# Start-up of the fused attention and MoE layer: constant and weight loads put on separate semaphores, start-up waits moved to first use, and the first normalisations rescheduled

A Trainium2 kernel in raw Bass, reviewed for correctness before it was run.

## The reference

~~~python
import numpy as np
import jax
import jax.numpy as jnp
def _softmax(x, axis=-1):
    return jax.nn.softmax(x, axis=axis)
def _gelu(x):
    return jax.nn.gelu(x, approximate=True)
def _silu(x):
    return jax.nn.silu(x)
def _sigmoid(x):
    return jax.nn.sigmoid(x)
def _layernorm(x, axis=-1, eps=1e-05):
    m = jnp.mean(x, axis=axis, keepdims=True)
    v = jnp.var(x, axis=axis, keepdims=True)
    return (x - m) / jnp.sqrt(v + eps)
def _scatter_add(tgt, idx, src, axis=0):
    return tgt.at[idx].add(src)
def _segment_sum(src, seg, n):
    return jax.ops.segment_sum(src, seg, n)
kernel_name = 'mk_seq_preln_d1_jaxref_r8_8e1583'
def setup_inputs(seed: int=0):
    np.random.seed(seed)
    _w = jnp.asarray
    def _L0_attn_setup():
        import jax, jax.numpy as jnp
        import numpy as np
        import math
        D_MODEL = 128
        N_HEADS = 16
        HEAD_DIM = D_MODEL // N_HEADS
        def rotary_embedding(dim, seq_len):
            inv_freq = 1.0 / 10000.0 ** (jnp.arange(0, dim, 2, dtype=jnp.float32) / dim)
            t = jnp.arange(seq_len, dtype=jnp.float32)
            freqs = t[:, None] * inv_freq[None, :]
            return jnp.concatenate((freqs, freqs), axis=-1)
        def apply_rope(x, rope):
            x1 = x[..., ::2]
            x2 = x[..., 1::2]
            ang = rope[..., ::2]
            c, s = (jnp.cos(ang), jnp.sin(ang))
            o1 = x1 * c - x2 * s
            o2 = x1 * s + x2 * c
            return jnp.stack((o1, o2), axis=-1).reshape(x.shape)
        key = jax.random.key(seed)
        ks = jax.random.split(key, 9)
        d = D_MODEL
        sc = 1.0 / math.sqrt(d)
        return {'x': jax.random.normal(ks[0], (2, 256, d), dtype=jnp.float32), 'Wq': jax.random.normal(ks[1], (d, d), dtype=jnp.float32) * sc, 'bq': jax.random.normal(ks[2], (d,), dtype=jnp.float32) * 0.02, 'Wk': jax.random.normal(ks[3], (d, d), dtype=jnp.float32) * sc, 'bk': jax.random.normal(ks[4], (d,), dtype=jnp.float32) * 0.02, 'Wv': jax.random.normal(ks[5], (d, d), dtype=jnp.float32) * sc, 'bv': jax.random.normal(ks[6], (d,), dtype=jnp.float32) * 0.02, 'Wo': jax.random.normal(ks[7], (d, d), dtype=jnp.float32) * sc, 'bo': jax.random.normal(ks[8], (d,), dtype=jnp.float32) * 0.02}
    _L0_attn_in = _L0_attn_setup()
    def _L0_ffn_setup():
        import jax, jax.numpy as jnp
        import numpy as np
        D_MODEL, FF_DIM = (128, 256)
        N_SHARED, N_ROUTED, TOP_K = (1, 8, 2)
        BATCH, SEQ = (2, 256)
        key = jax.random.key(seed)
        ks = jax.random.split(key, 8)
        init = lambda k, shape: jax.random.normal(k, shape, jnp.float32) * 0.02
        x = jax.random.normal(ks[0], (BATCH, SEQ, D_MODEL), jnp.float32)
        Wg = init(ks[1], (D_MODEL, N_ROUTED))
        Ws1 = init(ks[2], (D_MODEL, FF_DIM))
        Ws3 = init(ks[3], (D_MODEL, FF_DIM))
        Ws2 = init(ks[4], (FF_DIM, D_MODEL))
        We1 = init(ks[5], (N_ROUTED, D_MODEL, FF_DIM))
        We3 = init(ks[6], (N_ROUTED, D_MODEL, FF_DIM))
        We2 = init(ks[7], (N_ROUTED, FF_DIM, D_MODEL))
        return {'x': x, 'Wg': Wg, 'Ws1': Ws1, 'Ws3': Ws3, 'Ws2': Ws2, 'We1': We1, 'We3': We3, 'We2': We2}
    _L0_ffn_in = _L0_ffn_setup()
    _d = {'L0_attn_x': _L0_attn_in['x'], 'L0_attn_Wq': _L0_attn_in['Wq'], 'L0_attn_bq': _L0_attn_in['bq'], 'L0_attn_Wk': _L0_attn_in['Wk'], 'L0_attn_bk': _L0_attn_in['bk'], 'L0_attn_Wv': _L0_attn_in['Wv'], 'L0_attn_bv': _L0_attn_in['bv'], 'L0_attn_Wo': _L0_attn_in['Wo'], 'L0_attn_bo': _L0_attn_in['bo'], 'L0_ffn_Wg': _L0_ffn_in['Wg'], 'L0_ffn_Ws1': _L0_ffn_in['Ws1'], 'L0_ffn_Ws3': _L0_ffn_in['Ws3'], 'L0_ffn_Ws2': _L0_ffn_in['Ws2'], 'L0_ffn_We1': _L0_ffn_in['We1'], 'L0_ffn_We3': _L0_ffn_in['We3'], 'L0_ffn_We2': _L0_ffn_in['We2']}
    _x0 = _d['L0_attn_x']
    _d['L0_attn_x'] = jax.random.normal(jax.random.fold_in(jax.random.key(seed), 1), (16, 256, 128), dtype=_x0.dtype)
    del _x0
    return _d
def reference(L0_attn_x, L0_attn_Wq, L0_attn_bq, L0_attn_Wk, L0_attn_bk, L0_attn_Wv, L0_attn_bv, L0_attn_Wo, L0_attn_bo, L0_ffn_Wg, L0_ffn_Ws1, L0_ffn_Ws3, L0_ffn_Ws2, L0_ffn_We1, L0_ffn_We3, L0_ffn_We2):
    def _L0_attn_ref(x, Wq, bq, Wk, bk, Wv, bv, Wo, bo):
        import jax, jax.numpy as jnp
        import numpy as np
        import math
        D_MODEL = 128
        N_HEADS = 16
        HEAD_DIM = D_MODEL // N_HEADS
        def rotary_embedding(dim, seq_len):
            inv_freq = 1.0 / 10000.0 ** (jnp.arange(0, dim, 2, dtype=jnp.float32) / dim)
            t = jnp.arange(seq_len, dtype=jnp.float32)
            freqs = t[:, None] * inv_freq[None, :]
            return jnp.concatenate((freqs, freqs), axis=-1)
        def apply_rope(x, rope):
            x1 = x[..., ::2]
            x2 = x[..., 1::2]
            ang = rope[..., ::2]
            c, s = (jnp.cos(ang), jnp.sin(ang))
            o1 = x1 * c - x2 * s
            o2 = x1 * s + x2 * c
            return jnp.stack((o1, o2), axis=-1).reshape(x.shape)
        B, S, d = x.shape
        H, Dh = (N_HEADS, HEAD_DIM)
        q = (x @ Wq + bq).reshape(B, S, H, Dh).transpose(0, 2, 1, 3)
        k = (x @ Wk + bk).reshape(B, S, H, Dh).transpose(0, 2, 1, 3)
        v = (x @ Wv + bv).reshape(B, S, H, Dh).transpose(0, 2, 1, 3)
        rope = rotary_embedding(Dh, S)
        q = apply_rope(q, rope)
        k = apply_rope(k, rope)
        scores = jnp.einsum('bhqd,bhkd->bhqk', q, k) / math.sqrt(Dh)
        attn = jax.nn.softmax(scores, axis=-1)
        out = jnp.einsum('bhqk,bhkd->bhqd', attn, v)
        out = out.transpose(0, 2, 1, 3).reshape(B, S, d)
        return out @ Wo + bo
    def _L0_ffn_ref(x, Wg, Ws1, Ws3, Ws2, We1, We3, We2):
        import jax, jax.numpy as jnp
        import numpy as np
        D_MODEL, FF_DIM = (128, 256)
        N_SHARED, N_ROUTED, TOP_K = (1, 8, 2)
        BATCH, SEQ = (2, 256)
        B, S, d = x.shape
        E = Wg.shape[1]
        xf = x.reshape(-1, d)
        T = xf.shape[0]
        gates = jax.nn.sigmoid(xf @ Wg)
        vals, idx = jax.lax.top_k(gates, TOP_K)
        vals = vals / vals.sum(axis=-1, keepdims=True)
        w = jnp.zeros((T, E), x.dtype).at[jnp.arange(T)[:, None], idx].add(vals)
        shared = jax.nn.silu(xf @ Ws1) * (xf @ Ws3) @ Ws2
        h = jax.nn.silu(jnp.einsum('td,edf->tef', xf, We1)) * jnp.einsum('td,edf->tef', xf, We3)
        routed = jnp.einsum('tef,efd,te->td', h, We2, w)
        out = (shared + routed) / (N_SHARED + TOP_K)
        return out.reshape(B, S, d)
    x = L0_attn_x
    x = x + _L0_attn_ref(_layernorm(x, axis=-1), L0_attn_Wq, L0_attn_bq, L0_attn_Wk, L0_attn_bk, L0_attn_Wv, L0_attn_bv, L0_attn_Wo, L0_attn_bo)
    x = x + _L0_ffn_ref(_layernorm(x, axis=-1), L0_ffn_Wg, L0_ffn_Ws1, L0_ffn_Ws3, L0_ffn_Ws2, L0_ffn_We1, L0_ffn_We3, L0_ffn_We2)
    return x
_drawn_inputs = setup_inputs
def setup_inputs(seed=0):
    import zlib
    import numpy as np
    out = dict(_drawn_inputs(seed))
    spreads = {}
    factors = {'L0_attn_bq': 8.0,
     'L0_attn_bk': 8.0,
     'L0_attn_bo': 2.721,
     'L0_ffn_Wg': 8.0,
     'L0_ffn_Ws1': 8.0,
     'L0_ffn_Ws3': 8.0,
     'L0_ffn_Ws2': 8.0,
     'L0_ffn_We1': 8.0,
     'L0_ffn_We3': 8.0,
     'L0_ffn_We2': 8.0}
    for name, (base, spread) in spreads.items():
        noise = np.random.default_rng([zlib.crc32(name.encode()), seed]).standard_normal(out[name].shape)
        drawn = base * np.exp(spread * noise) if base else spread * noise
        out[name] = jnp.asarray(drawn.astype(out[name].dtype))
    for name, factor in factors.items():
        out[name] = (out[name] * factor).astype(out[name].dtype)
    return out
~~~

## The kernel before

This version passed the check below.

Parts that the change does not touch are left out, as marked.

~~~python
from contextlib import ExitStack
import concourse.bass as bass
from concourse import mybir
ALU = mybir.AluOpType
ACT = mybir.ActivationFunctionType
AX = mybir.AxisListType
F32 = mybir.dt.float32
F32R = mybir.dt.float32r
P = 128
NB = 16
S = 256
D = 128
H = 16
DH = 8
G = 4
J = 4
TT = S // P
NT = NB * TT
F = 256
FH = F // P
NE = 8
NEX = NE + 1
CH = 512
NCH = NB * S // CH
CT = CH // P
KA = 96
KB = 104
NBUF = 3
SCALE = float(DH) ** -0.5
EPS = 1e-5
C_ROPE = 0
C_IDENT = C_ROPE + 2 * S
C_MASK = C_IDENT + P
C_ALL = C_MASK + J
def layer_kernel(nc, x, w_att, b_cols, bv, bo, Wg, w_up, w_down, const, out):
    with ExitStack() as ctx:
        def sb(name, shape, dt=F32):
            return ctx.enter_context(nc.sbuf_tensor(name, shape, dt))
        def sem(name):
            return ctx.enter_context(nc.semaphore(name))
        X = sb("X", [P, NT, D])
        cst = sb("cst", [P, C_ALL])
        wraw = sb("wraw", [P, 6, D])
        wg = sb("wg", [P, NE])
        bcol = sb("bcol", [P, 4])
        brow = sb("brow", [P, 2, D])
        stat = sb("stat", [P, TT, 6])
# ... lines 48 to 60 left out
        HL = sb("HL", [P, 2, 2, S], F32R)
        QK = sb("QK", [P, NBUF, 2, G, S], F32R)
        KZ = sb("KZ", [P, NBUF, G, J, S], F32R)
        VX = sb("VX", [P, NBUF, TT, H, 32])
        MX = sb("MX", [P, TT, H])
        MHL = sb("MHL", [P, TT, G, 2, J], F32R)
        MT = sb("MT", [32, S], F32R)
        PR = sb("PR", [P, 8, TT, S])
        UT = sb("UT", [P, G, S])
# ... lines 70 to 73 left out
        XH = sb("XH", [P, NB * S], F32R)
        XL = sb("XL", [P, NB * S], F32R)
        GE = sb("GE", [P, NT, NE])
        WHL = sb("WHL", [P, NT, 2, NE], F32R)
        WC = sb("WC", [P, CT, 2 * NE])
# ... lines 79 to 82 left out
        UPW, DNW = 2 * 2 * F, 2 * FH * D
        HIDW = 3 * 2 * CH
# ... lines 85 to 87 left out
            return kz_flat[:, at + l * 2 * F:at + (l + 1) * 2 * F]
        def dn_part(e, l):
            at = QK1 + e * DNW if e < NE else NE * P + CH
            return qk_flat[:, at + l * FH * D:at + (l + 1) * FH * D].rearrange("p (v d) -> p v d", v=FH)
        hid_part = kz_flat[:, 0:HIDW].rearrange("p (n l t) -> p n l t", n=3, l=2)
        SEL = qk_flat[0:2 * NE, 0:NE * P].rearrange("p (e m) -> p e m", e=NE)
        WT = qk_flat[0:2 * NE, NE * P:NE * P + CH]
        work = PR[:, :, :, :].rearrange("p n a t -> p n (a t)")
        silu, silw, hid, wrow = work[:, 0:2, :], work[:, 2:4, :], work[:, 4:6, :], work[:, 6:8, :]
        yT = UT[:, :, :].rearrange("p g t -> p (g t)")[:, 0:CH]
        vx_flat = VX[:, :, :, :, :].rearrange("p n a h c -> p (n a h c)")
        def routing_tiles(n):
            at = TT * H * 32
            four = [vx_flat[:, at + k * n * NE:at + (k + 1) * n * NE].rearrange("p (t e) -> p t e", t=n)
                    for k in range(4)]
            flat = vx_flat[:, at + 4 * n * NE:at + (4 + NE) * n * NE]
            return four + [flat.rearrange("p (t e j) -> p t e j", t=n, e=NE),
                           flat.rearrange("p (t k) -> p t k", t=n)]
        ps = ctx.enter_context(nc.psum_tensor("ps", [P, 8, 512], F32))
        SA, SB, PU, PM = 0, 2, 5, 6
        ld = sem("ld")
        wld = sem("wld")
        xld = [sem(f"xld{n}") for n in range(4)]
        setup_dve = sem("setup_dve")
        setup_pool = sem("setup_pool")
        ve1 = sem("ve1"); ve2 = sem("ve2"); st1 = sem("st1"); mv1 = sem("mv1"); rs1 = sem("rs1")
        st2 = sem("st2"); mvs2 = sem("mvs2"); rs2 = sem("rs2")
        xn_ok = sem("xn_ok")
        xn2_ok = sem("xn2_ok")
        xt_ok = sem("xt_ok")
        xnT_ok = sem("xnT_ok")
        q_ok = sem("q_ok"); k_ok = sem("k_ok"); v_ok = sem("v_ok")
        rq_ok = sem("rq_ok"); rk_ok = sem("rk_ok")
        vx_ok = sem("vx_ok")
        bo_ok = sem("bo_ok")
        rot_ok = sem("rot_ok"); hi_ok = sem("hi_ok"); lo_ok = sem("lo_ok")
        qk_ok = [sem(f"qk_ok{g}") for g in range(G)]
        kz_ok = sem("kz_ok")
        sa_ok = sem("sa_ok")
        mx_ok = sem("mx_ok")
        mh_ok = sem("mh_ok"); ml_ok = sem("ml_ok")
# ... lines 129 to 146 left out
        sel_ok = sem("sel_ok")
        rt = sem("rt")
        wc_ok = sem("wc_ok"); wt_t = sem("wt_t"); wt_ok = sem("wt_ok")
        wb_t = sem("wb_t"); wb_ok = sem("wb_ok")
        gu_ok = sem("gu_ok")
        si_ok = sem("si_ok")
        sw_ok = sem("sw_ok")
        h_ok = sem("h_ok"); hh_ok = sem("hh_ok"); hl_ok = sem("hl_ok")
        dn_ok = sem("dn_ok")
        yT_ok = sem("yT_ok"); y_t = sem("y_t"); y_ok = sem("y_ok")
        out_ok = sem("out_ok")
        HV = NEX * FH
        G0, U0, Y0, M0 = 0, 2, 4, 5
        rope = cst[:, C_ROPE:C_ROPE + 2 * S].rearrange("p (a t) -> p a t", a=2)
        ident = cst[:, C_IDENT:C_IDENT + P]
        def mask(j):
            return cst[:, C_MASK + j:C_MASK + j + 1]
        x_v = x.rearrange("b (a p) d -> p (b a) d", p=P)
        out_v = out.rearrange("b (a p) d -> p (b a) d", p=P)
        XLOADS = (0, 2, 4, 16, NT)
        NLD = 6
        STACKS = 3
        def wrow_bank(e):
            return M0 + (e % 2 if e < 3 else (e + 1) % 2)
        def tiles(b):
            return bass.ds(b * TT, TT)
        def stages(i):
            return (0 <= i + 2 < NB, 0 <= i + 1 < NB, 0 <= i < NB, 0 <= i - 1 < NB, 0 <= i - 2 < NB)
        def run(eng, iteration):
            first = NBUF
            turns = (NB - 3 - first) // NBUF
            for i in range(-2, first):
                iteration(i, i % NBUF, stages(i), i)
            with eng.Fori(first, first + (turns - 1) * NBUF + 1, NBUF) as base:
                for r in range(NBUF):
                    iteration(base + r, (first + r) % NBUF, (True,) * 5, first)
            for i in range(first + turns * NBUF, NB + 2):
                iteration(i, i % NBUF, stages(i), i)
        block = ctx.enter_context(nc.Block())
        @block.sync
        def _(sp):
            for n, (lo, hi) in enumerate(zip(XLOADS, XLOADS[1:])):
                sp.dma_start(X[:, lo:hi, :], x_v[:, lo:hi, :]).then_inc(xld[n], 16)
                if n == 0:
                    sp.dma_start(cst[:, :], const).then_inc(ld, 16)
                    sp.dma_start(wraw[:, :, :], w_att.rearrange("p (n d) -> p n d", n=6)).then_inc(ld, 16)
            sp.dma_start(wg[:, :], Wg).then_inc(ld, 16)
            sp.dma_start(bcol[:, :], b_cols).then_inc(ld, 16)
            for n, b in enumerate((bv, bo)):
                sp.dma_start(brow[:, n, :], b.rearrange("(o d) -> o d", o=1).broadcast_to([P, D])).then_inc(ld, 16)
            sp.dma_start(up_raw[:, :, :], w_up).then_inc(wld, 16)
            sp.dma_start(dn_raw[:, :, :, :], w_down).then_inc(wld, 16)
            def iteration(i, ph, has, _):
                front, _, scores, _, _ = has
                if scores:
                    sp.wait_ge(mts_ok, i + 1)
                    for g in range(G):
                        sp.dma_start(QK[KA:KB, ph, 0, g, :].bitcast(F32), MT[8 * g:8 * g + 8, :].bitcast(F32)).then_inc(sh_ok[g], 16)
                if front:
                    f, pf = i + 2, (ph + 2) % NBUF
                    sp.wait_ge(lo_ok, f + 1)
                    flat = HL[:, :, :, :].rearrange("p a b t -> p (a b) t")
                    for g in range(G):
                        for r, (q, k) in enumerate(((0, 2), (1, 2), (0, 3))):
                            sp.dma_start(QK[32 * r:32 * r + 32, pf, :, g, :].bitcast(F32),
                                         flat[32 * g:32 * g + 32, q:k + 1:k - q, :].bitcast(F32)).then_inc(qk_ok[g], 16)
            run(sp, iteration)
            def store(c):
                sp.wait_ge(y_ok, c + 1)
                sp.dma_start(out_v[:, bass.ds(c * CT, CT), :], X[:, bass.ds(c * CT, CT), :]).then_inc(out_ok, 16)
            with sp.Fori(0, NCH, 1) as c:
                store(c)
            sp.wait_ge(out_ok, 16 * NCH)
        @block.gpsimd
        def _(pool):
            pool.memset(VX[:, :, :, :, :], 0.0).then_inc(setup_pool, 1)
            pool.wait_ge(setup_pool, 1)
            pool.memset(VX[:, :, :, :, DH:DH + 1], 1.0).then_inc(setup_pool, 1)
            pool.wait_ge(setup_dve, NBUF + 1)
            def root(b, v, r, ready, done):
                pool.wait_ge(ready, b + 1)
                pool.tensor_tensor(r[:, :], v[:, :], halves[:, :], op=ALU.pow).then_inc(done, 1)
            root(0, veps, rstd, ve1, rs1)
            pool.wait_ge(ld, 16 * NLD)
            def split_weights(e):
                pool.tensor_scalar(up_part(e, 0), up_raw[:, e, :], 1.0, 1.0, ALU.mult, ALU.mult)
                pool.tensor_scalar(dn_part(e, 0), dn_raw[:, e, :, :], 1.0, 1.0, ALU.mult, ALU.mult).then_inc(wh_ok, 1)
                pool.wait_ge(wh_ok, e + 1)
                pool.tensor_tensor(up_part(e, 1), up_raw[:, e, :], up_part(e, 0).bitcast(F32), op=ALU.subtract)
                pool.tensor_tensor(dn_part(e, 1), dn_raw[:, e, :, :], dn_part(e, 0).bitcast(F32),
                                   op=ALU.subtract).then_inc(wl_ok, 1)
            def iteration(i, ph, has, _):
                front, _, _, _, gates = has
                if front:
                    f, pf = i + 2, (ph + 2) % NBUF
                    pool.wait_ge(xn_ok, f + 1)
                    pool.tensor_tensor(X[:, tiles(f), :], X[:, tiles(f), :],
                                       brow[:, 1:2, :].broadcast_to([P, TT, D]), op=ALU.add).then_inc(bo_ok, 1)
                    pool.wait_ge(rk_ok, f + 1)
                    pool.wait_ge(rq_ok, f + 1)
                    pool.tensor_tensor(rc[:, :, :], rc[:, :, :], rs[:, :, :], op=ALU.add).then_inc(rot_ok, 1)
                    pool.wait_ge(hi_ok, f + 1)
                    pool.tensor_tensor(HL[:, :, 1, :], rc[:, :, :], HL[:, :, 0, :].bitcast(F32),
                                       op=ALU.subtract).then_inc(lo_ok, 1)
                if front and (not isinstance(i, int) or i + 3 < NB):
                    root(i + 3, veps, rstd, ve1, rs1)
                if gates:
                    root(i - 2, veps2, rstd2, ve2, rs2)
                if isinstance(i, int) and NB - 2 <= i <= NB:
                    pool.wait_ge(sb_ok, i * H)
                    if i == NB - 2:
# ... lines 258 to 289 left out
        def _(act):
            def evac_heads(b, half):
                act.wait_ge(pv_ok, b * G + 2 * half + 2)
                if half == 0 and (not isinstance(b, int) or b >= 1):
                    act.wait_ge(un_ok, b * TT)
                act.activation(UT[:, 2 * half:2 * half + 2, :], ps[:, PU, :].rearrange("p (g t) -> p g t", g=2),
                               ACT.Copy).then_inc(ut_ok, 1)
            def iteration(i, ph, has, _):
                front, _, scores, tail, gates = has
                if front:
                    f = i + 2
                    act.wait_ge(xt_ok, f + 1)
                    if not isinstance(i, int) or f >= 1:
                        act.wait_ge(v_ok, f)
                    act.activation(xnT[:, :], ps[:, PM + 1, 0:S], ACT.Copy).then_inc(xnT_ok, 1)
                if tail:
                    evac_heads(i - 1, 1)
                def hi_part():
                    f = i + 2
                    act.wait_ge(rot_ok, f + 1)
                    if not isinstance(i, int) or f >= 1:
                        for g in range(G):
                            act.wait_ge(qk_ok[g], 16 * STACKS * f)
                    act.activation(HL[:, :, 0, :], rc[:, :, :], ACT.Copy).then_inc(hi_ok, 1)
                def second_norm():
                    t = i - 2
                    act.wait_ge(xt2_ok, t + 1)
                    if not isinstance(i, int) or t >= 1:
                        act.wait_ge(xl_ok, t)
                    act.activation(xf[:, :], ps[:, PM + 1, 0:S], ACT.Copy).then_inc(xf_ok, 1)
# ... lines 320 to 338 left out
                for h in range(H):
                    if scores:
                        n = i * H + h
                        act.wait_ge(sb_ok, n + 1)
                        if h % G == 0 and (not isinstance(i, int) or H * i + h >= 8):
                            act.wait_ge(pv_ok, i * G + h // G - 1)
                        act.activation(PR[:, h % 8, :, :],
# ... lines 346 to 355 left out
            def hidden_hi(n, q):
                if not isinstance(n, int) or n >= 3:
                    act.wait_ge(dn_ok, n - 2)
                act.wait_ge(h_ok, n + 1)
                act.activation(hid_part[:, q % 3, 0, :], hid[:, q % 2, :], ACT.Copy).then_inc(hh_ok, 1)
            def sum_out(c):
                if not isinstance(c, int) or c >= 1:
                    act.wait_ge(y_t, c)
                act.wait_ge(dn_ok, c * HV + HV)
                act.activation(yT, ps[:, Y0, :], ACT.Copy).then_inc(yT_ok, 1)
            def chunk(c):
                dyn = not isinstance(c, int)
                for q in range(HV):
                    n = c * HV + q
# ... lines 370 to 373 left out
                    if dyn or n >= 1:
                        hidden_hi(n - 1, (q - 1) % HV)
                    if q % 2 and q // 2 < NE:
                        e = q // 2 + 1
                        m = c * NE + e
# ... lines 379 to 381 left out
                        act.activation(wrow[:, (e - 1) % 2, :], ps[:, wrow_bank(e), :], ACT.Copy).then_inc(wb_ok, 1)
                    if q == 1 and (dyn or c >= 1):
                        sum_out(c - 1)
            chunk(0)
# ... lines 386 to 390 left out
        def _(dve):
# ... lines 392 to 400 left out
                    last = dve.bn_aggr(m[:, a, :], st[:, a, :])
                last.then_inc(s_mv, 1)
                dve.wait_ge(s_mv, b + 1)
                dve.tensor_scalar(v[:, :], m[:, :, 1:2].rearrange("p a o -> p (a o)"), EPS, None,
                                  ALU.add).then_inc(done, 1)
            def norm_apply(src, dst, b, m, r, s_rs, done):
                dve.wait_ge(s_rs, b + 1)
                for a in range(TT):
                    last = dve.tensor_scalar(dst[:, a, :], src[:, a, :], m[:, a, 0:1], r[:, a:a + 1],
                                             ALU.subtract, ALU.mult)
                last.then_inc(done, 1)
            def first_apply(f, static):
                if not static:
                    dve.wait_ge(xt_ok, f)
                norm_apply(X[:, tiles(f), :], xn, f, mv, rstd, rs1, xn_ok)
            dve.wait_ge(xld[0], 16)
            norm_stats(X[:, tiles(0), :], stat, st1)
            dve.wait_ge(st1, 1)
            norm_mean(0, stat, mv, veps, mv1, ve1)
            first_apply(0, True)
            dve.wait_ge(ld, 16 * NLD)
            steps = [0]
            def step(ins):
                steps[0] += 1
                ins.then_inc(rt, 1)
                dve.wait_ge(rt, steps[0])
            def route(t0, t1):
                n = t1 - t0
                gate, rank, wsel, wpart, beats, beats_flat = routing_tiles(n)
                wsum, wrec = GE[:, t0:t1, 0:1], GE[:, t0:t1, 1:2]
                dve.wait_ge(ge_ok, t1 // TT)
                step(dve.tensor_scalar(gate, GE[:, t0:t1, :], 1.0, None, ALU.add))
                step(dve.reciprocal(gate, gate))
                dve.memset(beats_flat[:, :, 0:NE * NE:NE + 1], 0.0)
                for j in range(NE):
                    for e0, e1, op in ((0, j, ALU.is_gt), (j + 1, NE, ALU.is_ge)):
                        if e0 < e1:
                            last = dve.tensor_tensor(beats[:, :, e0:e1, j], gate[:, :, j:j + 1].broadcast_to([P, n, e1 - e0]),
                                                     gate[:, :, e0:e1], op=op)
                step(last)
                step(dve.tensor_reduce(rank, beats, op=ALU.add, axis=AX.X))
# ... lines 442 to 448 left out
            def iteration(i, ph, has, lowest):
                front, maxima, scores, tail, gates = has
                more = front and (not isinstance(i, int) or i + 3 < NB)
                def reduce(u):
                    if not maxima:
                        return
                    a = i + 1
                    if u == 0 and (not isinstance(i, int) or a >= 1):
                        dve.wait_ge(ml_ok, a)
                    dve.wait_ge(sa_ok, a * H + u + 1)
                    hp, qt = u // 2, u % 2
                    dve.tensor_reduce(MX[:, qt, 2 * hp:2 * hp + 2],
                                      ps[:, SA + u % 2, :].rearrange("p (h k) -> p h k", h=2),
                                      op=ALU.max, axis=AX.X).then_inc(mx_ok, 1)
                def rope_mul(n, wait, bank_, done):
                    f = i + 2
                    dve.wait_ge(wait, f + 1)
                    if n == 0 and (not isinstance(i, int) or f >= 1):
                        dve.wait_ge(lo_ok, f)
                    dve.scalar_tensor_tensor(rc[:, n, :], ps[:, PM + bank_, 0:S], bcol[:, 2 * n:2 * n + 1],
                                             rope[:, 0, :], op0=ALU.add, op1=ALU.mult)
                    dve.scalar_tensor_tensor(rs[:, n, :], ps[:, PM + bank_, S:2 * S], bcol[:, 2 * n + 1:2 * n + 2],
                                             rope[:, 1, :], op0=ALU.add, op1=ALU.mult).then_inc(done, 1)
                def values():
                    f, pf = i + 2, (ph + 2) % NBUF
                    dve.wait_ge(v_ok, f + 1)
                    if not isinstance(i, int) or i >= 1:
                        dve.wait_ge(pv_ok, i * G)
                    dve.tensor_tensor(VX[:, pf, :, :, 0:DH],
                                      ps[:, PM, 0:S].rearrange("p (a h d) -> p a h d", a=TT, h=H),
                                      brow[:, 0:1, :].rearrange("p o (h d) -> p o h d", h=H)
                                      .broadcast_to([P, TT, H, DH]), op=ALU.add).then_inc(vx_ok, 1)
                def statistics():
                    if isinstance(i, int) and i < 0:
                        for n in ((1,) if i == -2 else (2, 3)):
                            dve.wait_ge(xld[n], 16)
                    norm_stats(X[:, tiles(i + 3), :], stat, st1)
                    dve.wait_ge(st1, i + 4)
                def means():
                    norm_mean(i + 3, stat, mv, veps, mv1, ve1)
                def normalise(a):
                    t = i - 1
                    bk_ = PM + 1 - a
                    u = ps[:, bk_, :].rearrange("p (h c) -> p h c", h=H)
                    dve.wait_ge(un_ok, t * TT + a + 1)
                    dve.reciprocal(rden[:, a, :], u[:, :, DH:DH + 1].rearrange("p h o -> p (h o)")).then_inc(rd_ok, 1)
                    dve.wait_ge(rd_ok, t * TT + a + 1)
                    if a == 0 and (not isinstance(i, int) or t >= 1):
                        dve.wait_ge(at_ok, t)
                    dve.tensor_tensor(att[:, a, :].rearrange("p (h d) -> p h d", h=H), u[:, :, 0:DH],
                                      rden[:, a, :].rearrange("p (h o) -> p h o", o=1).broadcast_to([P, H, DH]),
                                      op=ALU.mult).then_inc(att_ok, 1)
                def second_apply():
                    if not gates:
                        return
                    gt = i - 2
                    if not isinstance(i, int) or gt >= 1:
                        dve.wait_ge(xt2_ok, gt)
                    norm_apply(X[:, tiles(gt), :], xn2, gt, mv2, rstd2, rs2, xn2_ok)
# ... lines 508 to 513 left out
                def split_maxima():
# ... lines 515 to 517 left out
                    if maxima:
                        dve.wait_ge(mx_ok, a * H + H)
                        if not isinstance(i, int) or a >= 1:
                            dve.wait_ge(mt_ok, a)
                        m = MX[:, :, :].rearrange("p a (g j) -> p a g j", g=G)
# ... lines 523 to 529 left out
                if scores:
                    reduce(0)
                    dve.wait_ge(mt_ok, i + 1)
                    if not isinstance(i, int) or i >= 1:
                        for g in range(G):
                            dve.wait_ge(sh_ok[g], 16 * i)
                    dve.tensor_copy(MT[:, :], ps[0:32, PM, 0:S]).then_inc(mts_ok, 1)
                if isinstance(i, int) and i == NB - 1:
                    dve.wait_ge(pv_ok, (NB - 1) * G)
                    route(0, NT // 2)
                if isinstance(i, int) and i == NB:
                    route(NT // 2, NT - 2 * TT)
                if isinstance(i, int) and i == NB + 1:
                    dve.wait_ge(sb_ok, NB * H)
                    dve.tensor_tensor(SEL, ident[0:2 * NE, 0:NE].rearrange("p (e o) -> p e o", o=1)
                                      .broadcast_to([2 * NE, NE, P]),
                                      ident[0:2 * NE, NE:2 * NE].rearrange("p (e o) -> p e o", o=1)
                                      .broadcast_to([2 * NE, NE, P]), op=ALU.add).then_inc(sel_ok, 1)
                front_first = front and not scores
                if front_first:
                    rope_mul(0, q_ok, 0, rq_ok)
                    rope_mul(1, k_ok, 1, rk_ok)
                    values()
                    statistics()
                    means()
                    first_apply(i + 3, False)
                    reduce(0)
                reduce(1); reduce(2); reduce(3)
                if front and not front_first:
                    rope_mul(0, q_ok, 0, rq_ok)
                reduce(4)
                if front and not front_first:
                    rope_mul(1, k_ok, 1, rk_ok)
                reduce(5)
                if front and not front_first:
                    values()
                    if more:
                        statistics()
                if gates:
                    dve.wait_ge(st2, i - 1)
                reduce(6)
                if more and not front_first:
                    means()
                if gates:
                    norm_mean(i - 2, stat2, mv2, veps2, mvs2, ve2)
                reduce(7); reduce(8)
                if tail:
                    normalise(0)
                reduce(9)
                if tail:
                    normalise(1)
                reduce(10)
                if more and not front_first:
                    first_apply(i + 3, False)
                reduce(11)
                second_apply()
                reduce(12); reduce(13); reduce(14)
                if tail:
                    residual()
                reduce(15)
                split_maxima()
                if tail:
                    norm_stats(X[:, tiles(i - 1), :], stat2, st2)
            run(dve, iteration)
            def hidden_lo(n, q):
                dve.wait_ge(hh_ok, n + 1)
                dve.tensor_tensor(hid_part[:, q % 3, 1, :], hid[:, q % 2, :], hid_part[:, q % 3, 0, :].bitcast(F32),
                                  op=ALU.subtract).then_inc(hl_ok, 1)
            def residual(c):
                dve.wait_ge(y_t, c + 1)
                rows = X[:, bass.ds(c * CT, CT), :]
                dve.tensor_tensor(rows, ps[:, M0 + 1, :].rearrange("p (a d) -> p a d", a=CT), rows,
                                  op=ALU.add).then_inc(y_ok, 1)
            def chunk(c):
                dyn = not isinstance(c, int)
                if dyn or c >= 1:
                    dve.wait_ge(wt_t, c)
                dve.tensor_copy(WC[:, :, :], WHL[:, bass.ds(c * CT, CT), :, :].rearrange("p t l e -> p t (l e)")
                                .bitcast(F32)).then_inc(wc_ok, 1)
                for q in range(HV):
# ... lines 610 to 616 left out
                    else:
                        dve.wait_ge(sw_ok, c * NE * FH + q - FH + 1)
                        dve.tensor_tensor(hid[:, q % 2, :], silw[:, q % 2, :], ps[:, U0 + q % 2, :],
                                          op=ALU.mult).then_inc(h_ok, 1)
                    if q == 0:
                        if dyn or c >= 1:
                            dve.wait_ge(wb_t, c * NE)
                        dve.wait_ge(wt_t, c + 1)
                        dve.tensor_copy(WT, ps[0:2 * NE, M0, :]).then_inc(wt_ok, 1)
                    if q == 5 and (dyn or c >= 1):
                        residual(c - 1)
            route(NT - 2 * TT, NT)
            chunk(0)
            with dve.Fori(1, NCH, 1) as c:
                chunk(c)
            hidden_lo(NCH * HV - 1, HV - 1)
            residual(NCH - 1)
        @block.tensor
        def _(pe):
            mm = pe.matmul
            pe.wait_ge(ld, 16 * NLD)
            pe.wait_ge(setup_pool, 2)
            def heads_out(b, pb, g):
                dyn = not isinstance(b, int)
                pe.wait_ge(ex_ok, b * H + 4 * g + 4)
                if g == 0:
                    pe.wait_ge(vx_ok, b + 1)
                    if dyn or b >= 1:
                        pe.wait_ge(ut_ok, b * 2)
                if g == 2:
                    pe.wait_ge(ut_ok, b * 2 + 1)
                for kt in range(TT):
                    for j in range(J):
                        last = mm(ps[32 * j:32 * j + 32, PU, (g % 2) * S:(g % 2 + 1) * S],
                                  VX[:, pb, kt, G * g + j, :], PR[:, (G * g + j) % 8, kt, :],
                                  start=kt == 0, stop=kt == TT - 1)
                last.then_inc(pv_ok, 1)
            def iteration(i, ph, has, _):
                front, maxima, scores, tail, gates = has
                dyn = not isinstance(i, int)
                f, t, gt = i + 2, i - 1, i - 2
                pa = (ph + 1) % NBUF
# ... lines 659 to 685 left out
                def project(n, bank_, done):
                    for s, w in enumerate((wraw[:, 2 * n, :], wraw[:, 2 * n + 1, :])):
                        last = mm(ps[:, PM + bank_, s * S:(s + 1) * S], w, xnT[:, :], start=True, stop=True)
                    last.then_inc(done, 1)
# ... lines 690 to 704 left out
                        last = pe.transpose(ps[0:32, PM, a * P:(a + 1) * P],
                                            MHL[:, a, :, :, :].rearrange("p g l j -> p (g l j)").bitcast(F32), ident)
                    last.then_inc(mt_ok, 1)
                def front_tokens():
                    if not front:
                        return
                    pe.wait_ge(xn_ok, f + 1)
                    if dyn or i >= 3:
                        pe.wait_ge(xf_ok, i - 2)
                    elif i == 2:
                        pe.wait_ge(atT_ok, i - 1)
                    elif i >= -1:
                        pe.wait_ge(rk_ok, f)
                    for a in range(TT):
                        last = pe.transpose(ps[:, PM + 1, a * P:(a + 1) * P], xn[:, a, :], ident)
                    last.then_inc(xt_ok, 1)
                def queries():
                    if not front:
                        return
                    pe.wait_ge(xnT_ok, f + 1)
                    if scores:
                        pe.wait_ge(mts_ok, i + 1)
                    elif i == -1:
                        pe.wait_ge(vx_ok, f)
                    project(0, 0, q_ok)
                def keys():
                    if front:
                        project(1, 1, k_ok)
                def values():
                    if not front:
                        return
                    pe.wait_ge(rq_ok, f + 1)
                    for a in range(TT):
                        last = mm(ps[:, PM, a * P:(a + 1) * P], xnT[:, a * P:(a + 1) * P], wraw[:, 4, :],
                                  start=True, stop=True)
                    last.then_inc(v_ok, 1)
                def rows_0():
                    if not tail:
                        return
                    pe.wait_ge(ut_ok, t * 2 + 2)
                    if front:
                        pe.wait_ge(rk_ok, f + 1)
                    else:
                        pe.wait_ge(xf_ok, gt)
                    back_to_rows(0, 1)
                def rows_1():
                    if not tail:
                        return
                    if front:
                        pe.wait_ge(vx_ok, f + 1)
                    elif scores:
                        pe.wait_ge(mts_ok, i + 1)
# ... lines 757 to 766 left out
                def output():
# ... lines 768 to 770 left out
                    for a in range(TT):
                        last = mm(ps[:, PM, a * P:(a + 1) * P], attT[:, a * P:(a + 1) * P], wraw[:, 5, :],
                                  start=True, stop=True)
                    last.then_inc(wo_ok, 1)
# ... lines 775 to 834 left out
            def up(c, q):
                dyn = not isinstance(c, int)
                n = c * HV + q
                e, v = q // FH, q % FH
                if not dyn and c == 0:
                    pe.wait_ge(wl_ok, e + 1)
                if dyn or n >= 2:
# ... lines 842 to 848 left out
            def down(c, q):
                e, v = q // FH, q % FH
                if q == 0 and (not isinstance(c, int) or c >= 1):
                    pe.wait_ge(yT_ok, c)
                pe.wait_ge(hl_ok, c * HV + q + 1)
                for k, (l, m) in enumerate(((0, 0), (0, 1), (1, 0))):
                    last = mm(ps[:, Y0, :], dn_part(e, l)[:, v, :], hid_part[:, q % 3, m, :],
                              start=q == 0 and k == 0, stop=q == HV - 1 and k == 2)
                last.then_inc(dn_ok, 1)
            def sum_rows(c):
# ... lines 859 to 862 left out
            def chunk(c):
                dyn = not isinstance(c, int)
                for k in range(NEX):
                    for q in (2 * k, 2 * k + 1):
# ... lines 867 to 879 left out
                    if e <= NE:
# ... lines 881 to 884 left out
                        elif e == 3:
                            pe.wait_ge(wb_ok, c * NE + 2)
                        elif e == 4 and (dyn or c >= 1):
                            pe.wait_ge(y_ok, c)
                        elif e >= 4:
                            pe.wait_ge(wb_ok, c * NE + e - 2)
                        mm(ps[:, wrow_bank(e), :], SEL[:, e - 1, :], WT, start=True, stop=True).then_inc(wb_t, 1)
                    if k == 1 and (dyn or c >= 1):
                        pe.wait_ge(wb_ok, c * NE + 1)
                        sum_rows(c - 1)
# ... lines 895 to 916 left out
def kernel(L0_attn_x, L0_attn_Wq, L0_attn_bq, L0_attn_Wk, L0_attn_bk, L0_attn_Wv, L0_attn_bv, L0_attn_Wo, L0_attn_bo,
# ... lines 918 to 921 left out
    def swapped(a):
        a = np.asarray(a)
        return a.reshape(a.shape[:-1] + (a.shape[-1] // 2, 2))[..., ::-1].reshape(a.shape)
    w_att = np.concatenate([np.asarray(L0_attn_Wq), swapped(L0_attn_Wq), np.asarray(L0_attn_Wk),
                            swapped(L0_attn_Wk), np.asarray(L0_attn_Wv), np.asarray(L0_attn_Wo)], axis=1)
    b_cols = np.stack([np.asarray(L0_attn_bq), swapped(L0_attn_bq), np.asarray(L0_attn_bk), swapped(L0_attn_bk)], axis=1)
    w1 = np.concatenate([np.asarray(L0_ffn_Ws1)[None], np.asarray(L0_ffn_We1)])
    w3 = np.concatenate([np.asarray(L0_ffn_Ws3)[None], np.asarray(L0_ffn_We3)])
    w2 = np.concatenate([np.asarray(L0_ffn_Ws2)[None], np.asarray(L0_ffn_We2)])
    w_up = np.concatenate([w1, w3], axis=2).transpose(1, 0, 2)
    w_down = w2.reshape(NEX, FH, P, D).transpose(2, 0, 1, 3)
    nc = bacc.Bacc("TRN2", target_bir_lowering=False, num_devices=1)
    arrays, args = {}, []
    for name, a in (("x", L0_attn_x), ("w_att", w_att), ("b_cols", b_cols), ("bv", L0_attn_bv), ("bo", L0_attn_bo),
                    ("Wg", L0_ffn_Wg), ("w_up", w_up), ("w_down", w_down), ("const", constants())):
        a = np.ascontiguousarray(a)
        arrays[f"in_{name}"] = a
        args.append(nc.dram_tensor(f"in_{name}", a.shape, mybir.dt.from_np(a.dtype), kind="ExternalInput").ap())
    args.append(nc.dram_tensor("out_0", (NB, S, D), F32, kind="ExternalOutput").ap())
# ... lines 941 to 944 left out
~~~

## The change

The change shortens the prologue. Constants, query/key weights and rotary bias columns get their own load semaphores, so TensorE and VectorE can begin on the first batch before the remaining weights and bias rows arrive. The waits for value weights, bias rows and the VX fill move to the first instructions that need them. In the pipeline-filling iterations, normalisation of the next batch moves behind the first score reductions, where the steady-state loop already has it.

~~~diff
--- before.py
+++ after.py
@@ -104,8 +104,11 @@
             return four + [flat.rearrange("p (t e j) -> p t e j", t=n, e=NE),
                            flat.rearrange("p (t k) -> p t k", t=n)]
         ps = ctx.enter_context(nc.psum_tensor("ps", [P, 8, 512], F32))
         SA, SB, PU, PM = 0, 2, 5, 6
+        cst_ld = sem("cst_ld")
+        wqk_ld = sem("wqk_ld")
+        bcol_ld = sem("bcol_ld")
         ld = sem("ld")
         wld = sem("wld")
         xld = [sem(f"xld{n}") for n in range(4)]
         setup_dve = sem("setup_dve")
@@ -163,9 +166,9 @@
             return cst[:, C_MASK + j:C_MASK + j + 1]
         x_v = x.rearrange("b (a p) d -> p (b a) d", p=P)
         out_v = out.rearrange("b (a p) d -> p (b a) d", p=P)
         XLOADS = (0, 2, 4, 16, NT)
-        NLD = 6
+        NLD = 4
         STACKS = 3
         def wrow_bank(e):
             return M0 + (e % 2 if e < 3 else (e + 1) % 2)
         def tiles(b):
@@ -187,12 +190,13 @@
         def _(sp):
             for n, (lo, hi) in enumerate(zip(XLOADS, XLOADS[1:])):
                 sp.dma_start(X[:, lo:hi, :], x_v[:, lo:hi, :]).then_inc(xld[n], 16)
                 if n == 0:
-                    sp.dma_start(cst[:, :], const).then_inc(ld, 16)
-                    sp.dma_start(wraw[:, :, :], w_att.rearrange("p (n d) -> p n d", n=6)).then_inc(ld, 16)
+                    sp.dma_start(cst[:, :], const).then_inc(cst_ld, 16)
+                    sp.dma_start(wraw[:, 0:4, :], w_att[:, 0:4 * D].rearrange("p (n d) -> p n d", n=4)).then_inc(wqk_ld, 16)
+                    sp.dma_start(bcol[:, :], b_cols).then_inc(bcol_ld, 16)
+                    sp.dma_start(wraw[:, 4:6, :], w_att[:, 4 * D:6 * D].rearrange("p (n d) -> p n d", n=2)).then_inc(ld, 16)
             sp.dma_start(wg[:, :], Wg).then_inc(ld, 16)
-            sp.dma_start(bcol[:, :], b_cols).then_inc(ld, 16)
             for n, b in enumerate((bv, bo)):
                 sp.dma_start(brow[:, n, :], b.rearrange("(o d) -> o d", o=1).broadcast_to([P, D])).then_inc(ld, 16)
             sp.dma_start(up_raw[:, :, :], w_up).then_inc(wld, 16)
             sp.dma_start(dn_raw[:, :, :, :], w_down).then_inc(wld, 16)
@@ -226,8 +230,9 @@
             def root(b, v, r, ready, done):
                 pool.wait_ge(ready, b + 1)
                 pool.tensor_tensor(r[:, :], v[:, :], halves[:, :], op=ALU.pow).then_inc(done, 1)
             root(0, veps, rstd, ve1, rs1)
+            pool.wait_ge(cst_ld, 16)
             pool.wait_ge(ld, 16 * NLD)
             def split_weights(e):
                 pool.tensor_scalar(up_part(e, 0), up_raw[:, e, :], 1.0, 1.0, ALU.mult, ALU.mult)
                 pool.tensor_scalar(dn_part(e, 0), dn_raw[:, e, :, :], 1.0, 1.0, ALU.mult, ALU.mult).then_inc(wh_ok, 1)
@@ -417,9 +422,10 @@
             norm_stats(X[:, tiles(0), :], stat, st1)
             dve.wait_ge(st1, 1)
             norm_mean(0, stat, mv, veps, mv1, ve1)
             first_apply(0, True)
-            dve.wait_ge(ld, 16 * NLD)
+            dve.wait_ge(cst_ld, 16)
+            dve.wait_ge(bcol_ld, 16)
             steps = [0]
             def step(ins):
                 steps[0] += 1
                 ins.then_inc(rt, 1)
@@ -470,8 +476,11 @@
                     dve.scalar_tensor_tensor(rs[:, n, :], ps[:, PM + bank_, S:2 * S], bcol[:, 2 * n + 1:2 * n + 2],
                                              rope[:, 1, :], op0=ALU.add, op1=ALU.mult).then_inc(done, 1)
                 def values():
                     f, pf = i + 2, (ph + 2) % NBUF
+                    if isinstance(i, int) and f == 0:
+                        dve.wait_ge(ld, 16 * NLD)
+                        dve.wait_ge(setup_pool, 2)
                     dve.wait_ge(v_ok, f + 1)
                     if not isinstance(i, int) or i >= 1:
                         dve.wait_ge(pv_ok, i * G)
                     dve.tensor_tensor(VX[:, pf, :, :, 0:DH],
@@ -551,9 +560,8 @@
                     rope_mul(1, k_ok, 1, rk_ok)
                     values()
                     statistics()
                     means()
-                    first_apply(i + 3, False)
                     reduce(0)
                 reduce(1); reduce(2); reduce(3)
                 if front and not front_first:
                     rope_mul(0, q_ok, 0, rq_ok)
@@ -578,9 +586,9 @@
                 reduce(9)
                 if tail:
                     normalise(1)
                 reduce(10)
-                if more and not front_first:
+                if more:
                     first_apply(i + 3, False)
                 reduce(11)
                 second_apply()
                 reduce(12); reduce(13); reduce(14)
@@ -633,10 +641,9 @@
             residual(NCH - 1)
         @block.tensor
         def _(pe):
             mm = pe.matmul
-            pe.wait_ge(ld, 16 * NLD)
-            pe.wait_ge(setup_pool, 2)
+            pe.wait_ge(cst_ld, 16)
             def heads_out(b, pb, g):
                 dyn = not isinstance(b, int)
                 pe.wait_ge(ex_ok, b * H + 4 * g + 4)
                 if g == 0:
@@ -721,8 +728,10 @@
                 def queries():
                     if not front:
                         return
                     pe.wait_ge(xnT_ok, f + 1)
+                    if isinstance(i, int) and i == -2:
+                        pe.wait_ge(wqk_ld, 16)
                     if scores:
                         pe.wait_ge(mts_ok, i + 1)
                     elif i == -1:
                         pe.wait_ge(vx_ok, f)
@@ -732,8 +741,10 @@
                         project(1, 1, k_ok)
                 def values():
                     if not front:
                         return
+                    if isinstance(i, int) and i == -2:
+                        pe.wait_ge(ld, 16 * NLD)
                     pe.wait_ge(rq_ok, f + 1)
                     for a in range(TT):
                         last = mm(ps[:, PM, a * P:(a + 1) * P], xnT[:, a * P:(a + 1) * P], wraw[:, 4, :],
                                   start=True, stop=True)
~~~

## The check

The check is the build for the chip, then a run in the instruction-level simulator with its race detector on. The run must end, and the outputs must be finite and agree with the reference within bounds. The ways it can end:

A. it passes
B. a data race: two accesses to the same memory (SBUF, PSUM or DRAM) that nothing orders, a PSUM bank conflict among them
C. a semaphore race: a wait that different increments can meet, or an increment or clear that is not ordered with a wait and can change what the wait sees
D. deadlock or hang: instructions wait on each other for ever, whether the build finds the cycle, the simulator stops, or the run times out
E. NaN or inf turns up in an output or on the way
F. wrong values: finite, but they differ from the reference by more than the check allows
G. a read of memory that was never written or still holds another tile's data, or an access out of bounds
H. the build refuses the kernel: no space, an operand or instruction that the hardware rules do not allow, or a check of the builder such as low-precision accumulation
I. the chip stops the program with an error

## The review, before the run

**Load counts.** `ld` now receives four increments of 16: `wraw[:, 4:6, :]`, `wg` and two `brow` rows. `NLD = 4` makes every `ld` wait 64, reachable only when all four have landed. `cst_ld`, `wqk_ld` and `bcol_ld` each carry one DMA and are waited at 16. SP issues all these loads without a preceding wait, so none can be held up by a consumer.

**Who reads each loaded buffer.**
- `cst`: DVE, Pool and PE each wait `cst_ld` before using rope, identity or masks. ACT has no wait of its own in the visible code. Its first act is `act.wait_ge(xt_ok, f + 1)`, which PE raises after `pe.wait_ge(cst_ld, 16)`, so any mask read on ACT stays ordered.
- `wraw[:, 0:4]`: read by `project(0)` and `project(1)`. `queries()` waits `wqk_ld` at i = -2. `keys()` has no `xnT_ok` wait, so it must follow `queries()` in PE order and inherits both.
- `wraw[:, 4]`: `values()` on PE waits `ld` at i = -2. `wraw[:, 5]` is first used with a tail (i = 1) and `wg` with gates (i = 2), both later on PE.
- `bcol`: read in `rope_mul` on DVE, after `bcol_ld`.
- `brow[:, 0]`: read in DVE `values()`, which waits `ld` when f == 0. `brow[:, 1]`: read on Pool, after its `ld` wait.

**VX, the place that deserves the least trust.** PE used to wait `setup_pool` 2, which also protected DVE's first write through `v_ok`. That wait is gone from PE. DVE now has `dve.wait_ge(setup_pool, 2)` before its first VX write, so the whole-buffer memset and the ones column are complete. PE reads VX only in `heads_out`, after `pe.wait_ge(vx_ok, b + 1)`. The chain Pool to DVE to PE is complete for batch 0, and program order covers later batches. Pool raises `setup_pool` twice before it waits on any other engine, so no cycle appears.

**Moved `first_apply`.** At i = -2 `maxima` is false, every `reduce` returns, and the order is unchanged in effect. At i = -1 it moves from before `reduce(0)` to after `reduce(10)`. Guard `more` is true for both, so it runs exactly once per batch.
- Deadlock: the call yields `xn_ok` = 3. The visible consumers are PE `front_tokens` and Pool, both at i = 0. Reductions at i = -1 need `sa_ok` 1 to 11 for batch 0, whose Q and K come from the i = -2 front. Nothing there needs `xn_ok` 3. The call's own waits are `xt_ok` 2, from PE at i = -1, and `rs1` 3, whose `ve1` is raised by `means()` before the reductions.
- `xn`: the `xt_ok` wait still protects it from being overwritten under the previous transposes.
- `mv`, `veps`, `rstd`: the next `norm_mean(3)` is in iteration 0, after the moved call. `root(3)` waits `ve1` 4, after that. This is the steady-state order.
- PSUM: no PE wait guarding banks PM or PM+1 changed. `front_tokens` still waits `rk_ok`. The later `xn_ok` only adds order.

**New waits and cycles.** On PE, `ld` precedes `rq_ok` in `values()`. On DVE, `ld` and `setup_pool` come after both rope products, so `rq_ok` is already issued. There is no circular wait.

**Shapes and build.** `w_att` is 128 by 768. Its slices are 512 and 256 columns, rearranged as 4 × 128 and 2 × 128, matching the destinations with contiguous last dimensions. The two `wraw` destinations do not overlap. Three more semaphores fit under the 256 on the core that the Trainium skill's overview gives, of which some are reserved. The new conditions test `isinstance(i, int)` first, so no runtime index is compared in Python.

**Numerics.** No arithmetic changes.

The remaining doubt is a left-out reader that leaned on the old combined wait. The ACT chain through `xt_ok` and the direct waits elsewhere leave little room for one.

Chances: A 92%, B 3%, C 1%, D 2%, E 0.3%, F 0.5%, G 0.7%, H 0.4%, I 0.1%.

Forecast: A

## The result

The version passed the check.

## Which parts matter

Each of these was run through the same check:

- the change without its part at lines 167 to 194 (from `NLD = 6`) of the kernel before: deadlocked ("DeadlockException: Deadlock detected! / simulate(): machine quiescent with 7 timeline(s) still parked — deadlock: /   core 0 I-2108: parked on SemWait { wait: SyncWait { sync_type: semaphore, id: 100, ant_name: Some("cst_ld"), wait_mode: sem_ge_imm, wait_value: Some(16), wait_reg: None }, receive_overhead_ns: 11 }")
- the change without its part at lines 230 to 421 (from `pool.wait_ge(ld, 16 * NLD)`) of the kernel before: passed the check

## Why

**Load semaphores.** SP issues the `cst`, `wraw[:, 0:4, :]` and `bcol` loads with one increment of 16 each, on `cst_ld`, `wqk_ld` and `bcol_ld`. Four loads remain on `ld`: `wraw[:, 4:6, :]`, `wg` and two `brow` rows. They give 64, and `16 * NLD` with `NLD = 4` is 64. Had `NLD` stayed 6 beside the new loads, the waits would ask for 96 and never be met (not run).

The run without the part at lines 167 to 194 shows how closely the producers and waits are coupled. There SP still sends the constants with `.then_inc(ld, 16)`, and nothing increments `cst_ld`. The waiters are PE at the top of its block, DVE after `first_apply(0, True)` and Pool after `root(0, veps, rstd, ve1, rs1)`. No instruction in any engine's order supplies the increment, so this is a missing producer and not a cycle. The tool names a timeline parked on `cst_ld` with value 16. It does not name its engine.

**Constants and rotary biases.** DVE waits `cst_ld` and `bcol_ld` before its iterations. The run without the part at lines 230 to 421 removes both of these and Pool's `cst_ld` wait. In their place DVE waits `ld` at 64 before its iterations, and the check still passed.

For `cst`, DVE has another chain. `rope_mul` waits `q_ok`, which PE raises after its own `pe.wait_ge(cst_ld, 16)`. For `bcol`, no shown line waits `bcol_ld` in that run. What remains is that `bcol` is issued on the same SP queue before the four `ld` loads. Whether the detector credits that order or does not track this case is not settled. The explicit wait lets the change drop DVE's early wait on `ld` without depending on that order.

**Weights.** PE waits `wqk_ld` in `queries()` and `ld` in `values()`, both at i = -2. Later uses follow in PE order. A `queries()` without its wait could multiply by weights still in flight (not run).

**VX.** PE no longer waits `setup_pool`. The zero fill is ordered before DVE's first write twice over. Pool waits `setup_pool` 1 before `root(0, ...)`, and `first_apply(0, True)` waits that root's `rs1`. The new `dve.wait_ge(setup_pool, 2)` covers it directly.

DVE's `values()` writes columns `0:DH`, so the ones at `DH:DH + 1` do not overlap that write. They matter to PE, which reads VX after `pe.wait_ge(vx_ok, b + 1)`. The new DVE wait carries the ones to PE through `vx_ok`. Without it, that read would lean on Pool's instruction order (not run).

**Moved `first_apply`.** At i = -2 all reductions return, so the effective order does not change. At i = -1 it writes batch 2 after `reduce(10)`. Its waits are `xt_ok` 2, from PE's transposes for batch 1, and `rs1` 3, from `root(2)`, whose `ve1` comes from the earlier `means()`. The reductions before it need batch 0's scores, while the shown consumers of `xn_ok` 3 are in iteration 0. Keeping the old call as well would have applied and counted a batch twice (not run).

The PE code that issues scores is left out. For those lines the full pass, not a reading, shows that nothing parks.

## On a chip

The pass without DVE's `bcol_ld` wait shows that the simulator's verdict alone does not establish that every load has its own ordering. The Trainium skill's page "DMA: Bandwidth & Descriptors" says completion is not FIFO per issuing engine, so the explicit waits kept here are the sounder basis. No chip run and no timing is shown, so the intended earlier start is unmeasured.

## The review in hindsight

The forecast was right. The deciding step was listing each loaded buffer with its readers and checking that every reader still had a wait, together with the count of four `ld` increments against `NLD = 4`. The check of `first_apply` at i = -1, with `xt_ok` 2 and `rs1` 3, closed the deadlock question for the visible lines.

One omission is in the VX paragraph, whose conclusion was right. It says the old PE wait "also protected DVE's first write through `v_ok`" and treats the new DVE wait as its replacement. It does not notice that `first_apply(0, True)` already orders the zero fill through `rs1`. It also does not separate the ones column from the columns DVE writes. The new wait also carries the ones to PE. The chain it names, Pool to DVE to PE, does carry them.

The review did not say which waits had a second cover. For `cst` on DVE, the `q_ok` chain was readable in the code.

## What to carry to other kernels

When one load semaphore is split into several, recount the increments against every wait and confirm that each new semaphore has a producer. The run without the new loads parked on `cst_ld` for lack of one. Then list the readers of each buffer and name the wait or chain that covers each. A pass with a wait removed does not prove that wait useless on a chip.
